# A change to a kernel

A Trainium2 kernel in Tile for eight cores. Each change is traced through the code before it is run; then its result is given, and at the end why.

## The inputs

From the reference program:

~~~python
kernel_name = 'mk_prb_d1_jaxref_r4_7d77a6'
~~~

The reference program's inputs, by name, type and shape, before any split over the cores:

~~~text
L0_attn_queries: bfloat16 [4, 1024, 256]
L0_attn_Wq: bfloat16 [256, 1024]
L0_attn_Wkv: bfloat16 [256, 2048]
L0_attn_Wout: bfloat16 [1024, 256]
L0_attn_bout: bfloat16 [256]
L0_ffn_w_gate: bfloat16 [704, 256]
L0_ffn_w_up: bfloat16 [704, 256]
L0_ffn_w_down: bfloat16 [256, 704]
~~~

## The kernel

This version passes the check below. Parts that the changes do not touch are left out, as marked.

~~~python
import numpy as np
from concourse import bass, mybir
from concourse.libnrt import (
    PhysicalAddress,
    get_dma_mask_from_physical,
    logical_to_physical_core_id,
)
from concourse.masks import make_identity
BF = mybir.dt.bfloat16
F32 = mybir.dt.float32
ALU = mybir.AluOpType
ACT = mybir.ActivationFunctionType
AX = mybir.AxisListType
ENG = mybir.EngineType
NTOK = 1024
HALF = 512
NP = 4
NKT = 8
RN22 = float(2.0**22)
SIXTH = float((1.0 + 2.0**-21) / 6.0)
GUARD_MID = float(127 << 23)
GUARD_DEV = float(96 << 23)
T0 = 16.9
ORDER = (
    117, 118, 110, 1, 6, 132, 112, 97, 4, 10, 17, 46, 125, 43, 2, 33, 12, 61, 45, 25, 26, 27, 28, 47, 135, 126,
    21, 22, 23, 24, 122, 19, 7, 9, 0, 5, 87, 3, 44, 111, 73, 15, 119, 8, 18, 14, 35, 36, 37, 38, 39, 40, 41, 42,
    29, 76, 11, 13, 98, 89, 16, 140, 141, 75, 85, 78, 50, 51, 52, 53, 31, 20, 91, 34, 48, 49, 32, 99, 65, 66, 67,
    68, 62, 60, 116, 104, 113, 54, 55, 56, 57, 64, 30, 100, 101, 102, 103, 138, 139, 114, 115, 120, 121, 133, 134,
    58, 63, 106, 107, 108, 109, 129, 80, 59, 79, 74, 130, 131, 69, 70, 71, 72, 86, 92, 123, 124, 77, 81, 82, 83,
    84, 105, 93, 94, 95, 96, 127, 128, 136, 137, 88, 90
)
DUE = (
    ((0, 1, 4, 5, 6, 7), -43.5),
    ((20, 21, 22, 25, 26, 27), -4.5),
    ((46, 47, 48), 11.5),
    ((55, 56, 57, 60, 61, 62), 1.0),
    ((63, 64, 65, 66, 67, 68, 71), -30.0),
    ((73, 74, 75, 76, 77, 78, 79, 80, 83), -0.5),
    ((98, 99, 100), -4.5),
    ((104, 105, 106, 109, 110, 111), -53.5),
    ((132, 133, 134, 135, 136, 137, 140), 56.5),
    ((143, 144, 145), -20.0),
    ((148, 149, 150), -12.5),
    ((151, 152, 153, 154, 155, 156, 157, 158, 161), 15.0),
    ((180, 181, 182, 183, 184, 185, 188), 3.5),
    ((193, 194, 195), 117.5),
    ((213, 214, 215, 216, 217, 218, 221), 74.0),
    ((224, 225, 226), -40.5),
    ((241, 242, 243, 244, 245, 246, 249), -25.0),
    ((252, 253, 254), -29.0),
    ((312,), 87.0),
)
ON = (
)
def input_shard_spec():
    return {
        "L0_attn_queries": (("core_a", "core_b"), None, None),
        "L0_ffn_w_gate": (("core_a", "core_b", "hbm"), None),
        "L0_ffn_w_up": (("core_a", "core_b", "hbm"), None),
        "L0_ffn_w_down": (("core_a", "core_b", "hbm"), None),
    }
def _rope_tables():
    inv = 1.0 / 10000.0 ** (np.arange(0, 32, 2, dtype=np.float32) / np.float32(32))
    ang = np.arange(NTOK, dtype=np.float32)[:, None] * inv[None, :].astype(np.float32)
    cos, sin = np.cos(ang).astype(np.float32), np.sin(ang).astype(np.float32)
    c = np.ones((64, NTOK), np.float32)
    s = np.zeros((64, NTOK), np.float32)
    c[0:32:2], c[1:32:2] = cos.T, cos.T
    s[0:32:2], s[1:32:2] = -sin.T, sin.T
    tab = np.stack([np.concatenate([c, c]), np.concatenate([s, s])], axis=1)
    return tab
class Op:
    def __init__(self, eng, cost, fn, deps=(), bg=None, lat=0.2, ring=None):
        self.eng, self.cost, self.fn, self.deps, self.bg, self.lat, self.ring = eng, cost, fn, list(deps), bg, lat, ring
        self.costs = eng if isinstance(eng, dict) else {"DVE": cost, "ACT": cost - 0.1} if eng == "any" else {eng: cost}
        self.end = None
        self.after = []
        self.readers = []
class Planner:
    def __init__(self, t0, rings):
        self.t = {e: t0 for e in ("PE", "DVE", "ACT", "Pool", "SP")}
        self.rings = {k: [[] for _ in range(n)] for k, n in rings.items()}
        self.fill, self.smm, self.pend = [], [], []
    def add(self, *a, **k):
        op = Op(*a, **k)
        (self.smm if op.ring == "s" else self.fill if op.eng == "PE" else self.pend).append(op)
        return op
    def ready(self, op, eng):
        t = self.t[eng]
        for d in op.deps:
            if d.end is None:
                return None
            t = max(t, d.end + (d.lat if d.eng_used != eng or eng != "PE" else 0))
        if op.ring:
            for d in self.rings[op.ring][0]:
                if d.end is None:
                    return None
                t = max(t, d.end + 0.1)
        if any(d.end is None for d in op.after):
            return None
        return t
    def emit(self, op, eng, start):
        if op.ring:
            r = self.rings[op.ring]
            r.pop(0)
            r.append(op.readers)
        op.eng_used = eng
        op.end = start + op.costs[eng]
        self.t[eng] = op.end
        op.fn(eng)
    def pick(self, eng):
        best = None
        bgs = None
        for op in self.pend:
            if eng not in op.costs:
                continue
            t = self.ready(op, eng)
            if t is None:
                continue
            if len(op.costs) > 1:
                t += 0.25 if eng == "ACT" else op.costs[eng] - min(op.costs.values())
            if op.bg is None:
                if best is None or t < best[0]:
                    best = (t, op)
            else:
                key = (max(t, self.t[eng] + 0.05), op.bg)
                if bgs is None or key < bgs[0]:
                    bgs = (key, op, t)
        if bgs and (best is None or bgs[2] + 0.5 * bgs[1].costs[eng] < best[0]):
            return bgs[2], bgs[1]
        return best
    def pick_pe(self):
        c = None
        for i, op in enumerate(self.fill[: self.window]):
            t = self.ready(op, "PE")
            if t is not None and (c is None or t + self.skip * i < c[2]):
                c = (t, op, t + self.skip * i)
        if self.smm:
            t = self.ready(self.smm[0], "PE")
            if t is not None and (c is None or t <= c[0] + self.s_bias):
                return t, self.smm[0]
        return c and c[:2]
    def keep_busy(self, t):
        a, r = self.t["PE"], self.rings["m"]
        n = int((t - a - 0.25) / 0.22)
        if n > 0 and all(d.end is not None and d.end <= a for slot in r for d in slot):
            r.pop(0)
            r.append([])
            self.idle(n)
    def run(self):
        while self.fill or self.smm or self.pend:
            c = []
            p = self.pick_pe()
            if p:
                c.append((p[0], 1, "PE", p[1]))
            for i, e in enumerate(("DVE", "ACT", "Pool", "SP")):
                p = self.pick(e)
                if p:
# ... lines 159 to 162 left out
            if self.smm and op is self.smm[0]:
                self.smm.remove(op)
                self.emit(op, eng, t + (0 if self.last_s else 0.2))
                self.last_s = True
            else:
                (self.fill if eng == "PE" else self.pend).remove(op)
                if eng == "PE":
                    self.last_s = False
                self.emit(op, eng, t)
def kernel(tc, ins, outs):
# ... lines 173 to 184 left out
    with ExitStack() as es:
        const = es.enter_context(tc.sbuf_pool(name="const", bufs=1))
        small = es.enter_context(tc.sbuf_pool(name="small", bufs=3))
        rope = es.enter_context(tc.sbuf_pool(name="rope", bufs=4))
        ptp = es.enter_context(tc.sbuf_pool(name="pt", bufs=2))
        ffn = es.enter_context(tc.sbuf_pool(name="ffn", bufs=2))
        ffn1 = es.enter_context(tc.sbuf_pool(name="ffn1", bufs=1))
        dram = es.enter_context(tc.tile_pool(name="dram", bufs=1, space=bass.MemoryType.DRAM))
        psS = es.enter_context(tc.psum_pool(name="psS", bufs=3))
        psM = es.enter_context(tc.psum_pool(name="psM", bufs=2))
        xt = const.tile([128, 8, 256], BF, name="xt")
        wq = const.tile([128, 2, 512], BF, name="wq")
        wk = const.tile([128, 2, 512], BF, name="wk")
        wv = const.tile([128, 2, 512], BF, name="wv")
        tab = const.tile([128, 2, NTOK], BF, name="tab")
        wf = const.tile([128, 3, 176], BF, name="wf")
        bo = const.tile([128, 256], BF, name="bo")
        wo = const.tile([128, 2, 4, 256], BF, name="wo")
        def load_x(eng, t, n, sel):
            eng.dma_start(
                out=xt[:, t : t + n, :],
                in_=x_in[0, bass.ds(sel * HALF + (t % 4) * 128, n * 128), :].rearrange("(t p) d -> p t d", p=128),
            )
        wcols = lambda w, o: w[:, bass.ds(hh * 512 + o, 512)].rearrange("(c p) n -> p c n", p=128)
        with tc.manual_schedule(engines={ENG.SP, ENG.Activation}):
            eps = const.tile([128, 1], F32, name="eps")
            nc.vector.memset(eps[:], 1e-5)
            zeros = const.tile([128, 512], BF, name="zeros")
            nc.vector.memset(zeros[:], 0.0)
            load_x(nc.sync, 0, 2, oth)
            load_x(nc.scalar, 2, 2, oth)
            warm = const.tile([128, 1], F32, name="warm")
            nc.scalar.activation(out=warm[:], in_=eps[:], func=ACT.Sqrt)
            nc.sync.dma_start(out=wk[:], in_=wcols(wkv_in, 0))
            nc.sync.dma_start(out=wq[:], in_=wcols(wq_in, 0))
            nc.sync.dma_start(out=tab[:, :, 0:512], in_=table[:, :, bass.ds(oth * HALF, HALF)])
            load_x(nc.sync, 4, 4, hh)
            nc.scalar.dma_start(out=wv[:], in_=wcols(wkv_in, 1024))
            nc.sync.dma_start(out=tab[:, :, 512:1024], in_=table[:, :, bass.ds(hh * HALF, HALF)])
            for i, w in enumerate((wg_in, wu_in, wd_in)):
                nc.sync.dma_start(out=wf[:, i, :], in_=w[:, :].flatten().rearrange("(p f) -> p f", p=128))
            nc.sync.dma_start(out=bo[:], in_=bo_in[None, :].broadcast_to((128, 256)))
            nc.sync.dma_start(out=wo[:, 0], in_=wo_in[bass.ds(hh * 512, 512), :].rearrange("(c p) n -> p c n", p=128))
            nc.sync.dma_start(out=wo[:, 1], in_=wo_in[bass.ds(oth * 512, 512), :].rearrange("(c p) n -> p c n", p=128))
        ident = const.tile([128, 128], BF, name="ident")
        make_identity(nc, ident[:])
        V = const.tile([128, NKT, 8, 65], BF, name="V")
        nc.gpsimd.memset(V[:, :, :, 64:65], 1.0)
        ones = const.tile([128, 1], BF, name="ones")
        nc.gpsimd.memset(ones[:], 1.0)
        fin = [const.tile([128, w], BF, name=f"fin{b}") for b, w in enumerate((512, 256, 260))]
        every = [const.tile([128, 8, w], BF, name=f"every{b}") for b, w in enumerate((512, 256))]
        last = [const.tile([64, 8, 260], BF, name=f"last{i}") for i in range(2)]
        nc.gpsimd.memset(fin[2][:, 256:260], 0.0)
        wqs = const.tile([128, 2, 128], BF, name="wqs")
        wks = const.tile([128, 2, 128], BF, name="wks")
        def swap_cols(eng, dst, src):
            a, b_ = (t.rearrange("p c (n two) -> p c n two", two=2) for t in (src, dst))
            for j in range(2):
                eng.tensor_copy(out=b_[:, :, :, j], in_=a[:, :, :, 1 - j])
        swap_cols(nc.gpsimd, wks[:], wk[:, :, 0:128])
        swap_cols(nc.gpsimd, wqs[:], wq[:, :, 0:128])
        mv = const.tile([128, 8, 2], F32, name="mv")
        rstd = const.tile([128, 8], F32, name="rstd")
        nb = const.tile([128, 8], F32, name="nb")
        xn = const.tile([128, 8, 256], BF, name="xn")
        xnT = const.tile([128, 2, NTOK], BF, name="xnT")
        def ln_stats(ts):
            sts = []
            for t in ts:
                sts.append(small.tile([128, 6], F32, name=f"st{t % 4}"))
                nc.vector.bn_stats(out=sts[-1][:], in_=xt[:, t, :])
            for t, st in zip(ts, sts):
                nc.vector.bn_aggr(out=mv[:, t, :], in_=st[:])
        def ln_rstd(b, neg):
            bs = slice(b * 4, b * 4 + 4)
            sd = small.tile([128, 4], F32, name="sd")
            nc.scalar.activation(out=sd[:], in_=mv[:, bs, 1], func=ACT.Sqrt, bias=eps[:])
            nc.vector.reciprocal(out=rstd[:, bs], in_=sd[:])
            if neg:
                nc.vector.scalar_tensor_tensor(out=nb[:, bs], in0=mv[:, bs, 0], scalar=-1.0, in1=rstd[:, bs], op0=ALU.mult, op1=ALU.mult)
        def ln_xn(t, eng):
            if eng is nc.scalar:
                nc.scalar.activation(out=xn[:, t, :], in_=xt[:, t, :], func=ACT.Identity, scale=rstd[:, t : t + 1], bias=nb[:, t : t + 1])
            else:
                eng.tensor_scalar(
                    out=xn[:, t, :], in0=xt[:, t, :], scalar1=mv[:, t, 0:1], scalar2=rstd[:, t : t + 1],
                    op0=ALU.subtract, op1=ALU.mult,
                )
        def job_xT(tp, act):
            ps = psM.tile([128, 2, 2, 128], BF, name="m", tag="m")
            for i in range(2):
                for c in range(2):
                    nc.tensor.transpose(out=ps[:, c, i, :], in_=xn[:, tp * 2 + i, c * 128 : c * 128 + 128], identity=ident[:])
            (nc.scalar.copy if act else nc.vector.tensor_copy)(
                out=xnT[:, :, tp * 256 : tp * 256 + 256], in_=ps[:].rearrange("p c i q -> p c (i q)")
            )
        pl = Planner(T0, {"m": 2, "s": 3})
        pl.window, pl.s_bias, pl.skip, pl.last_s = 57, -0.05, 0.01, False
        add = pl.add
        def idle(n):
            ps = mtile([128, 512], F32)
            for _ in range(n):
                nc.tensor.matmul(ps[:], lhsT=zeros[:, 0:128], rhs=zeros[:], start=True, stop=True)
        pl.idle = idle
        E = {"DVE": nc.vector, "ACT": nc.scalar, "Pool": nc.gpsimd, "SP": nc.sync}
        def copy(eng, out, in_):
            (nc.scalar.copy if eng == "ACT" else nc.vector.tensor_copy)(out=out, in_=in_)
        def mtile(shape, dt):
            return psM.tile(shape, dt, name="m", tag="m")
        QT = const.tile([128, NP, NTOK], BF, name="QT")
        KT = const.tile([128, NP, NTOK], BF, name="KT")
        done = {}
        def proj(ps, w, sl):
            for c in range(2):
                nc.tensor.matmul(ps, lhsT=w[:, c, :], rhs=xnT[:, c, sl], start=c == 0, stop=c == 1)
        def qk0(name, w, ws, dst, qb, deps):
            sl = slice(qb * 512, qb * 512 + 512)
            d = {}
            def mm(i, m):
                def f(_):
                    d["ps", i] = mtile([128, 512], F32)
                    proj(d["ps", i][:], m, sl)
                return f
            def t1(_):
                d["t1"] = rope.tile([128, 512], BF, name="t1")
                nc.vector.tensor_tensor(out=d["t1"][:], in0=d["ps", 0][:], in1=tab[:, 0, sl], op=ALU.mult)
            def ev(eng):
                d["t2"] = rope.tile([128, 512], BF, name="t2")
                copy(eng, d["t2"][:], d["ps", 1][:])
            def t2(_):
                nc.vector.tensor_tensor(out=d["t2"][:], in0=d["t2"][:], in1=tab[:, 1, sl], op=ALU.mult)
            def ad(_):
                nc.vector.tensor_tensor(out=dst[:, 0, sl], in0=d["t1"][:], in1=d["t2"][:], op=ALU.add)
            a = add("PE", 0.5, mm(0, w[:, :, 0:128]), deps, ring="m")
            b_ = add("PE", 0.5, mm(1, ws), deps, ring="m")
            o1 = add("DVE", 0.6, t1, [a])
            o2 = add("ACT", 0.48, ev, [b_])
            a.readers, b_.readers = [o1], [o2]
            o3 = add("DVE", 0.34, t2, [o2])
            done[name, 0, qb] = add("DVE", 0.34, ad, [o1, o3])
        def qk(name, w, dst, p, qb, due):
            sl = slice(qb * 512, qb * 512 + 512)
            d = {}
            def mm(_):
                d["ps"] = mtile([128, 512], F32)
                proj(d["ps"][:], w[:, :, p * 128 : p * 128 + 128], sl)
            def ev(eng):
                d["raw"] = rope.tile([128, 512], BF, name="raw")
                copy(eng, d["raw"][:], d["ps"][:])
            def sw(_):
                d["sw"] = rope.tile([128, 512], BF, name="sw")
                r2, s2 = (t[:].rearrange("(n two) f -> n two f", two=2) for t in (d["raw"], d["sw"]))
                for j in range(2):
                    nc.sync.dma_start(out=s2[:, j, :], in_=r2[:, 1 - j, :])
            def t1(eng):
                E[eng].tensor_tensor(out=dst[:, p, sl], in0=d["raw"][:], in1=tab[:, 0, sl], op=ALU.mult)
            def t2(eng):
                E[eng].tensor_tensor(out=d["sw"][:], in0=d["sw"][:], in1=tab[:, 1, sl], op=ALU.mult)
            def ad(eng):
                E[eng].tensor_tensor(out=dst[:, p, sl], in0=dst[:, p, sl], in1=d["sw"][:], op=ALU.add)
            a = add("PE", 0.5, mm, [xTop[2 * qb], xTop[2 * qb + 1]], ring="m")
            e = add("any", 0.58, ev, [a] + ringdep("rope"))
            a.readers = [e]
            dm = add("SP", 0.8, sw, [e], lat=2.3)
            o1 = add({"DVE": 0.34, "Pool": 1.11}, 0, t1, [e], bg=due)
            o2 = add({"DVE": 0.34, "Pool": 1.11}, 0, t2, [dm], bg=due)
            o3 = add({"DVE": 0.34, "Pool": 1.11}, 0, ad, [o1, o2], bg=due)
            used("rope", [o3])
            done[name, p, qb] = o3
        rings = {"rope": [[]] * 4}
        def ringdep(k):
            return list(rings[k][0])
        def used(k, ops):
            rings[k] = rings[k][1:] + [ops]
        def v(kt):
            d = {}
            def mm(_):
                d["ps"] = mtile([128, 512], F32)
                for c in range(2):
                    nc.tensor.matmul(d["ps"][:], lhsT=xnT[:, c, kt * 128 : kt * 128 + 128], rhs=wv[:, c, :], start=c == 0, stop=c == 1)
            def ev(eng):
                copy(eng, V[:, kt, :, 0:64], d["ps"][:].rearrange("p (h d) -> p h d", d=64))
            a = add("PE", 0.5, mm, [xTop[kt // 2]], ring="m")
            a.readers = [add("any", 0.58, ev, [a])]
            done["V", kt] = a.readers[0]
        def xT(tp):
            d = {}
            def mm(_):
                d["ps"] = mtile([128, 2, 2, 128], BF)
                for i in range(2):
                    for c in range(2):
                        nc.tensor.transpose(out=d["ps"][:, c, i, :], in_=xn[:, tp * 2 + i, c * 128 : c * 128 + 128], identity=ident[:])
            def ev(eng):
                copy(eng, xnT[:, :, tp * 256 : tp * 256 + 256], d["ps"][:].rearrange("p c i q -> p c (i q)"))
            a = add("PE", 0.3, mm, [xnop[tp * 2], xnop[tp * 2 + 1]], ring="m")
            xTop[tp] = add("any", 0.4, ev, [a])
            a.readers = [xTop[tp]]
        def quant(src, dst, n, deps, due):
            nb_ = n // 16
            P = 128
# ... lines 386 to 388 left out
            def f1(_):
                d["am"] = small.tile([P, nb_], F32, name="q_am")
                nc.vector.tensor_reduce(out=d["am"][:], in_=blk(src()), axis=AX.X, op=ALU.max, apply_absolute_value=True)
            def f2(_):
                d["sc"] = small.tile([P, nb_], F32, name="q_sc")
                nc.vector.tensor_scalar(out=d["sc"][:], in0=d["am"][:], scalar1=SIXTH, scalar2=1e-12, op0=ALU.mult, op1=ALU.max)
            def f3(_):
                d["rs"] = small.tile([P, nb_], F32, name="q_rs")
                nc.vector.reciprocal(out=d["rs"][:], in_=d["sc"][:])
            def f4(eng):
                d["v"] = ffn.tile([P, n], F32, name="q_v")
                E[eng].tensor_tensor(out=blk(d["v"][:]), in0=blk(src()), in1=rsb(d["rs"]), op=ALU.mult)
            def f5(eng):
                d["c"] = ffn.tile([P, n], F32, name="q_c")
                if eng == "ACT":
                    nc.scalar.activation(out=d["c"][:], in_=d["v"][:], func=ACT.Abs)
                    return
                nc.vector.tensor_scalar(
                    out=d["c"][:].bitcast(mybir.dt.int32), in0=d["v"][:].bitcast(mybir.dt.int32), scalar1=0x7FFFFFFF,
                    scalar2=None, op0=ALU.bitwise_and,
                )
            def f6(_):
                nc.vector.tensor_scalar(out=d["c"][:], in0=d["c"][:], scalar1=1.0, scalar2=RN22, op0=ALU.max, op1=ALU.mult)
            def f7(_):
                nc.gpsimd.tensor_tensor(out=d["v"][:], in0=d["v"][:], in1=d["c"][:], op=ALU.add)
            def f8(_):
                nc.gpsimd.tensor_tensor(out=d["v"][:], in0=d["v"][:], in1=d["c"][:], op=ALU.subtract)
            def f9(eng):
                E[eng].tensor_tensor(out=blk(dst()), in0=blk(d["v"][:]), in1=rsb(d["sc"]), op=ALU.mult)
# ... lines 418 to 420 left out
            o = add("DVE", 0.05 + 0.43 * m, f3, [o], bg=due)
            dp = {"DVE": 0.05 + 1.08 * m, "Pool": 2.4 * m}
            o = add(dp, 0, f4, [o] + ringdep("q"), bg=due)
            o = add({"DVE": 0.05 + 0.57 * m, "ACT": 0.2 + 0.72 * m}, 0, f5, [o], bg=due)
            o = add("DVE", 0.05 + 0.57 * m, f6, [o], bg=due)
            o = add("Pool", 2.4 * m, f7, [o])
            o = add("Pool", 2.4 * m, f8, [o])
            o = add(dp, 0, f9, [o], bg=due)
            used("q", [o])
            return o
        rings["q"] = [[]] * 2
        wqd = const.tile([128, 528], BF, name="wqd")
        wdr = dram.tile([3, 22528], BF, name="wdr")
        wrow = const.tile([88, 2, 256], BF, name="wrow")
        wdrow = const.tile([32, 768], BF, name="wdrow")
        nc.gpsimd.memset(wdrow[:, 704:768], 0.0)
        wmine = const.tile([128, 544], BF, name="wmine")
        wall = const.tile([128, 8, 544], BF, name="wall")
        def ffn_weights(deps, due):
            o = quant(lambda: wf[:].rearrange("p a b -> p (a b)"), lambda: wqd[:], 528, deps, due)
            d = {}
            def bounce(_):
                nc.sync.dma_start(out=wdr[:, :].rearrange("a (p f) -> p a f", p=128), in_=wqd[:].rearrange("p (a f) -> p a f", a=3))
                nc.sync.dma_start(out=wrow[:], in_=wdr[0:2, :].rearrange("a (p f) -> p a f", p=88))
                nc.sync.dma_start(out=wdrow[:, 0:704], in_=wdr[2, :].rearrange("(p f) -> p f", p=32))
            def mm(_):
                ps = d["ps"] = mtile([128, 1024], BF)
                for i in range(2):
                    for c in range(2):
                        o_ = (i * 2 + c) * 88
                        nc.tensor.transpose(out=ps[:, o_ : o_ + 88], in_=wrow[:, i, c * 128 : c * 128 + 128], identity=ident[0:88, 0:88])
                for c in range(6):
                    o_ = 352 + c * 32
                    nc.tensor.transpose(out=ps[:, o_ : o_ + 32], in_=wdrow[:, c * 128 : c * 128 + 128], identity=ident[0:32, 0:32])
            def ev(eng):
                copy(eng, wmine[:], d["ps"][:, 0:544])
            def send(_):
                with tc.collective(replica_groups=groups, shared_outs=[wall[:]], sems=1) as cc:
                    (recv,) = cc.sems
                    inc = cc.remote_dma_broadcast_einops(wall[:], wmine[:], remote_sem=recv, repeat="R p f -> S p R f")
                    cc.wait_inc(recv, inc, acquire=[wall[:]])
            o = add("SP", 0.3, bounce, [o], lat=5.5)
            done["wrow"] = o
            def finish():
                a = add("PE", 0.5, mm, [done["wrow"]], ring="m")
                e = add("any", 0.5, ev, [a])
                a.readers = [e]
                done["wall"] = add("Pool", 0.3, send, [e], lat=5.0)
            return finish
        blocks = [(p, o, n) for o, n in ((0, 512), (512, 256), (768, 128), (896, 128)) for p in range(NP)]
        OTX = const.tile([128, NP * 512 + 32], BF, name="OTX")
        ORX = const.tile([128, NP * 512 + 32], BF, name="ORX")
        split = lambda t: t[:, 0 : NP * 512].rearrange("p (a q) -> p a q", a=NP)
        RC = [const.tile([128, 32], F32, name=f"RC{q}") for q in range(2)]
        nc.gpsimd.memset(RC[1][:], 1.0)
        OT = [split(OTX), const.tile([128, NP, 512], BF, name="OT1")]
        OR = split(ORX)
# ... lines 478 to 483 left out
        def pt(i):
            j, u0 = PT[i]
            return pt_tile[j][:, u0:8]
        def scores(i):
# ... lines 488 to 490 left out
            for u in range(NKT // per):
                d = {}
                def mm(_, u=u, d=d):
                    s = d["s"] = psS.tile([128, 2, 512], F32, name="s")
                    for j in range(per):
                        kt = u * per + j
                        for h in range(2):
                            r = slice(h * 64, h * 64 + 64)
                            nc.tensor.matmul(
                                s[:, h, j * nq : j * nq + nq], lhsT=KT[r, p, kt * 128 : kt * 128 + 128], rhs=QT[r, p, q0 : q0 + nq],
                                start=True, stop=True, tile_position=(h * 64, 0),
                            )
                def ex(_, u=u, d=d):
                    if PT[i][0] not in pt_tile:
                        pt_tile[PT[i][0]] = ptp.tile([128, NKT, 2, 512], BF, name="PT")
                    nc.scalar.activation(out=pt(i)[:, u], in_=d["s"][:], func=ACT.Exp, scale=0.125)
                deps = [done["K", p, (u * per) // 4], done["Q", p, q0 // 512]]
                a = add("PE", 0.28, mm, deps, ring="s")
                old = [o for b in pt_blocks.get(PT[i][0] - 2, []) for o in pvop[b]] if u == 0 and PT[i][1] == 0 else []
                e = add("ACT", 0.905, ex, [a] + old)
                a.readers = [e]
                e.after = exps["all"][-1:]
                exps["all"].append(e)
                exps[i, u] = e
        def pv_mm(ps, i, h, qt, kt, start, stop):
            p, q0, nq = blocks[i]
            per = 512 // nq
            o = (kt % per) * nq + qt * 128
            nc.tensor.matmul(ps, lhsT=pt(i)[:, kt // per, h, o : o + 128], rhs=V[:, kt, 2 * p + h, :], start=start, stop=stop)
        def pv(i):
            blk = blocks[i]
            p, q0, nq = blk
            n = nq // 128
            qb, o = q0 // 512, (q0 % 512) // 128
            pvop[i] = []
            nops = []
            banks = [[0], [1]] if n == 4 else [[0, 1]]
            ng = min(4, 2 * n)
            for heads in banks:
                nh = len(heads)
                d = {}
                groups_ = [(h, qt) for h in heads for qt in range(n)]
                def mm(_, g=0, d=d, groups_=groups_, heads=heads, nh=nh):
                    if g == 0:
                        d["ps"] = mtile([128, nh, n, 65], F32)
                    h, qt = groups_[g]
                    for kt in range(NKT):
                        pv_mm(d["ps"][:, h - heads[0], qt, :], i, h, qt, kt, kt == 0, kt == NKT - 1)
                def nrm(_, d=d, heads=heads, nh=nh):
                    ps = d["ps"]
                    if blk not in On:
                        On[blk] = small.tile([128, 4, 128], BF, name="On")
                    rec = RC[qb][:].rearrange("p (a h t) -> p a h t", a=NP, h=2)[:, p, heads[0] : heads[0] + nh, o : o + n]
                    nc.vector.reciprocal(out=rec, in_=ps[:, :, :, 64])
                    nc.vector.tensor_tensor(
                        out=On[blk][:, 0:n, heads[0] * 64 : heads[0] * 64 + nh * 64].rearrange("p t (h d) -> p h t d", h=nh),
                        in0=ps[:, :, :, 0:64], in1=rec.unsqueeze(3).broadcast_to((128, nh, n, 64)), op=ALU.mult,
                    )
                first = None
                for g in range(ng):
                    f = lambda e_, g=g, mm=mm: mm(e_, g)
                    deps = ([exps[i, u] for u in range(8 * nq // 512)] + [done["V", kt] for kt in range(NKT)]) if g == 0 else [last]
                    last = add("PE", 0.3, f, deps, ring="m" if g == 0 else None)
                    first = first or last
                    pvop[i].append(last)
                nop = add("DVE", 0.37 + 0.045 * ng, nrm, [last])
                first.readers = [nop]
                nops.append(nop)
            d2 = {}
            def tr(_):
                d2["ps"] = mtile([128, 512], BF)
                for qt in range(n):
                    nc.tensor.transpose(out=d2["ps"][:, qt * 128 : qt * 128 + 128], in_=On[blk][:, qt, :], identity=ident[:])
            def ev(eng):
                copy(eng, OT[qb][:, p, q0 % 512 : q0 % 512 + nq], d2["ps"][:, 0:nq])
            def finish():
                a = add("PE", 0.07 * n, tr, nops, ring="m")
                e = add("any", 0.1 + 0.07 * n, ev, [a])
                a.readers = [e]
                done["OT", i] = e
            return finish
        def exchange():
            def cp(_):
                nc.vector.tensor_copy(out=OTX[:, NP * 512 :], in_=RC[0][:])
            def send(_):
                with tc.collective(replica_groups=groups, shared_outs=[ORX[:]], sems=2) as cc:
                    recv, passed = cc.sems
                    met = cc.remote_sem_update_broadcast(passed).ins
                    for arm in tc.SwitchCoreId([ENG.Pool], n=512):
                        rank = arm.logical % 8
                        lp = arm.logical - rank + (rank ^ 1)
                        pd = logical_to_physical_core_id(lp, arm.node_id_4, trn_type="TRN2")
                        mask = get_dma_mask_from_physical(arm.pa.phys, pd)
                        pa = PhysicalAddress.from_phys(pd)
                        cc.remote_dma_fused([
                            bass.RemoteDMATransfer(
                                dma_engine_mask=mask, srcs=[OTX[:]],
                                dsts=[bass.Dst(ORX[:], rid=pa.rid, pnc=pa.pnc, write_sem=recv.sem)],
                                alu_op=bass.HOSTGEN_ALU_COPY,
                            )
                        ])
                    cc.wait_inc(recv, 16, acquire=[ORX[:]])
                    cc.wait_inc(passed, met.remote_sem_inc(), acquire=[ORX[:]])
            o = add("DVE", 0.1, cp, [done["OT", 3]])
            done["OR"] = add("Pool", 0.3, send, [o], lat=5.0)
        xq = const.tile([128, 4, 256], BF, name="xq")
        xqT = const.tile([128, 2, 512], BF, name="xqT")
        acc = const.tile([128, 4, 256], F32, name="acc")
        hq = [const.tile([128, 768], BF, name=f"hq{t}") for t in range(2)]
        for t in range(2):
            nc.gpsimd.memset(hq[t][:, 704:768], 0.0)
        hT = const.tile([128, 2, 6, 128], BF, name="hT")
        def xquant(tp, due):
            d = {}
            def f(i):
                def g(eng):
                    if i == 0:
                        d["x"] = ffn.tile([128, 2, 256], F32, name="xnf")
                    t = 4 + tp * 2 + i
                    if eng == "ACT":
                        nc.scalar.activation(out=d["x"][:, i, :], in_=xt[:, t, :], func=ACT.Identity, scale=rstd[:, t : t + 1], bias=nb[:, t : t + 1])
                        return
                    nc.vector.tensor_scalar(
                        out=d["x"][:, i, :], in0=xt[:, t, :], scalar1=mv[:, t, 0:1], scalar2=rstd[:, t : t + 1],
                        op0=ALU.subtract, op1=ALU.mult,
                    )
                return g
            def ac(i):
                def g(_):
                    t = tp * 2 + i
                    nc.gpsimd.tensor_tensor(out=acc[:, t, :], in0=xt[:, 4 + t, :], in1=bo[:], op=ALU.add)
                return g
            a0 = add("DVE", 0.33, f(0), [done["K", 0, 1]], bg=due)
            a1 = add("DVE", 0.33, f(1), [a0], bg=due)
            o = quant(lambda: d["x"][:].rearrange("p t d -> p (t d)"),
                      lambda: xq[:, tp * 2 : tp * 2 + 2, :].rearrange("p t d -> p (t d)"), 512, [a1], due)
            for i in range(2):
                done["acc0", tp * 2 + i] = add("Pool", 0.63, ac(i), [o])
            d2 = {}
            def mm(_):
                d2["ps"] = mtile([128, 2, 2, 128], BF)
                for i in range(2):
                    for c in range(2):
                        nc.tensor.transpose(out=d2["ps"][:, c, i, :], in_=xq[:, tp * 2 + i, c * 128 : c * 128 + 128], identity=ident[:])
            def ev(eng):
                copy(eng, xqT[:, :, tp * 256 : tp * 256 + 256], d2["ps"][:].rearrange("p c i q -> p c (i q)"))
            def finish():
                a = add("PE", 0.3, mm, [o], ring="m")
                a.readers = [add("any", 0.4, ev, [a])]
                done["xqT", tp] = a.readers[0]
            return finish
        hf = {}
        def gu(t, j):
            d = {}
            def mm(name, off):
                def f(_):
                    ps = d[name] = mtile([128, 352], F32)
                    for c in range(2):
                        nc.tensor.matmul(
                            ps[:], lhsT=xqT[:, c, t * 128 : t * 128 + 128],
                            rhs=wall[:, j * 4 : j * 4 + 4, off + c * 88 : off + c * 88 + 88], start=c == 0, stop=c == 1,
                        )
                return f
            def th(_):
                d["th"] = ffn.tile([128, 352], F32, name="th")
                nc.scalar.activation(out=d["th"][:], in_=d["g"][:], func=ACT.Tanh, scale=0.5)
            def ha(_):
                d["ha"] = ffn.tile([128, 352], F32, name="ha")
                nc.vector.scalar_tensor_tensor(out=d["ha"][:], in0=d["th"][:], scalar=1.0, in1=d["g"][:], op0=ALU.add, op1=ALU.mult)
            def hm(_):
                if t not in hf:
                    hf[t] = ffn.tile([128, 704], F32, name="hf")
                nc.vector.scalar_tensor_tensor(
                    out=hf[t][:, j * 352 : j * 352 + 352], in0=d["ha"][:], scalar=0.5, in1=d["u"][:], op0=ALU.mult, op1=ALU.mult
                )
            a = add("PE", 0.34, mm("g", 0), [done["wall"], done["xqT", t // 2]], ring="m")
            b_ = add("PE", 0.34, mm("u", 176), [a], ring="m")
            o1 = add("ACT", 0.36, th, [a])
            o2 = add("DVE", 0.44, ha, [o1])
            o3 = add("DVE", 0.44, hm, [o2, b_] + ringdep("hf"))
            a.readers, b_.readers = [o2], [o3]
            done["hf", t, j] = o3
        rings["hf"] = [[]] * 2
        def hquant(t, due):
            done["hq", t] = quant(lambda: hf[t][:], lambda: hq[t % 2][:, 0:704], 704,
                                  [done["hf", t, 0], done["hf", t, 1]] + ([done["hT", t - 2]] if t >= 2 else []), due)
            used("hf", [done["hq", t]])
        def htr(t):
            d = {}
            def mm(_):
                d["ps"] = mtile([128, 6, 128], BF)
                for c in range(6):
                    nc.tensor.transpose(out=d["ps"][:, c, :], in_=hq[t % 2][:, c * 128 : c * 128 + 128], identity=ident[:])
            def ev(eng):
                copy(eng, hT[:, t % 2], d["ps"][:])
            a = add("PE", 0.45, mm, [done["hq", t]] + ([done["down", t - 2]] if t >= 2 else []), ring="m")
            a.readers = [add("any", 0.55, ev, [a])]
            done["hT", t] = a.readers[0]
        def down(t):
            d = {}
            def mm(_):
                ps = d["ps"] = mtile([128, 256], F32)
                for c in range(6):
                    nc.tensor.matmul(ps[:], lhsT=hT[:, t % 2, c, :], rhs=wall[:, :, 352 + c * 32 : 384 + c * 32], start=c == 0, stop=c == 5)
            def ad(_):
                nc.vector.tensor_tensor(out=acc[:, t, :], in0=d["ps"][:], in1=acc[:, t, :], op=ALU.add)
            a = add("PE", 0.8, mm, [done["hT", t]], ring="m")
            a.readers = [add("DVE", 0.34, ad, [a, done["acc0", t]])]
            done["down", t] = a.readers[0]
        osrc = [(1, OR, p) for p in range(NP)] + [(0, OT[1], p) for p in range(NP)]
        def out_mm(ps, t, ks):
            for k in ks:
                o, src, p = osrc[k]
                nc.tensor.matmul(ps, lhsT=src[:, p, t * 128 : t * 128 + 128], rhs=wo[:, o, p, :], start=k == 0, stop=k == 7)
        def outp(t):
            d = {}
            def mm(_):
                d["ps"] = mtile([128, 256], F32)
                out_mm(d["ps"][:], t, range(8))
            def ad(_):
                nc.vector.tensor_tensor(out=fin[max(t - 1, 0)][:, t % 2 * 256 * (t < 2) : t % 2 * 256 * (t < 2) + 256], in0=d["ps"][:], in1=acc[:, t, :], op=ALU.add)
            a = add("PE", 1.1, mm, [done["OR"], done["down", t]] + [done["OT", i] for i in (range(4, 8) if t < 2 else range(8, 12))], ring="m")
            a.readers = [add("DVE", 0.34, ad, [a])]
            done["fin", t] = a.readers[0]
        def gather(b):
            with tc.collective(replica_groups=groups, shared_outs=[every[b][:]], sems=1) as cc:
                (recv,) = cc.sems
                inc = cc.remote_dma_broadcast_einops(every[b][:], fin[b][:], remote_sem=recv, repeat="R p f -> S p R f")
                cc.wait_inc(recv, inc, acquire=[every[b][:]])
        def gather_last():
            with tc.collective(replica_groups=groups, shared_outs=[t[:] for t in last], sems=2) as cc:
                inc = [
                    cc.remote_dma_broadcast_einops(t[:], fin[2][i * 64 : i * 64 + 64, :], remote_sem=cc.sems[i], repeat="R p f -> S p R f")
                    for i, t in enumerate(last)
                ]
                for i, t in enumerate(last):
                    cc.wait_inc(cc.sems[i], inc[i], acquire=[t[:]])
        o_view = out[:, :, :].rearrange("b (h t p) d -> p t (b h) d", h=2, p=128)
        def store0():
            for r in range(8):
                nc.sync.dma_start(out=o_view[:, 0:2, r], in_=every[0][:, r, :].rearrange("p (t d) -> p t d", d=256))
        def store1():
            nc.sync.dma_start(out=o_view[:, 2, 0], in_=fin[1][:])
            nc.sync.dma_start(out=o_view[:, 2, 1:8], in_=every[1][:, 1:8, :])
        def store2():
            nc.sync.dma_start(out=o_view[:, 3, 0], in_=fin[2][:, 0:256])
            for i, eng in enumerate((nc.sync, nc.scalar)):
                eng.dma_start(out=o_view[i * 64 : i * 64 + 64, 3, 1:8], in_=last[i][:, 1:8, 0:256])
        def last_tile():
            d = {}
            def pvm(kts):
                def f(_):
                    if kts[0] == 0:
                        d["pv"] = mtile([128, 2, 65], F32)
                    for kt in kts:
                        for h in range(2):
                            nc.tensor.matmul(
                                d["pv"][:, h, :], lhsT=pt(15)[:, kt // 4, h, kt % 4 * 128 : kt % 4 * 128 + 128], rhs=V[:, kt, 6 + h, :],
                                start=kt == 0 and h == 0, stop=kt == NKT - 1, skip_group_check=True,
                            )
                return f
            def nrm(_):
                d["on"] = small.tile([128, 4, 128], BF, name="On")
                nc.vector.reciprocal(out=last_rec, in_=d["pv"][:, :, 64])
                nc.vector.tensor_tensor(
                    out=d["on"][:, 0, :].rearrange("p (h d) -> p h d", h=2), in0=d["pv"][:, :, 0:64],
                    in1=last_rec.unsqueeze(2).broadcast_to((128, 2, 64)), op=ALU.mult,
                )
            def tr(_):
                d["tr"] = mtile([128, 128], BF)
                nc.tensor.transpose(out=d["tr"][:], in_=d["on"][:, 0, :], identity=ident[:])
            def ev(_):
                nc.vector.tensor_copy(out=OT[1][:, NP - 1, 384:512], in_=d["tr"][:])
            def om(ks):
                def f(_):
                    if ks[0] == 0:
                        d["po"] = psS.tile([128, 2, 512], F32, name="s")
                    out_mm(d["po"][:, 0, 0:256], 3, ks)
                return f
            def ad(_):
                nc.vector.tensor_tensor(out=fin[2][:, 0:256], in0=d["po"][:, 0, 0:256], in1=acc[:, 3, :], op=ALU.add)
            c = add("PE", 0.9, om(range(6)), [done["OR"], done["OT", 12], done["OT", 13], pl.smm[-1]], ring="s")
            pl.smm.remove(c)
            pl.fill.append(c)
            c6 = add("PE", 0.15, om([6]), [c, done["OT", 14]])
            a = add("PE", 0.3, pvm(range(4)), [exps[15, 0]] + [done["V", kt] for kt in range(NKT)], ring="m")
            b = add("PE", 0.3, pvm(range(4, 8)), [a, exps[15, 1]])
# ... lines 778 to 781 left out
            t.readers = [e]
            g = add("DVE", 0.4, lambda _: guard_most(), [done["OR"], done["OT", 14]], bg=99)
            n.after = [g]
            add("DVE", 0.1, lambda _: guard_last(), [e])
            c7 = add("PE", 0.15, om([7]), [c6, e])
            c.readers = [add("DVE", 0.34, ad, [c7, done["down", 3]])]
            pl.goal = c.readers[0]
        dev = const.tile([128, 2, 32], F32, name="dev")
        last_rec = RC[1][:].rearrange("p (a h t) -> p a h t", a=NP, h=2)[:, NP - 1, :, 3]
        def guard_most():
            nc.vector.tensor_scalar(
                out=dev[:, 0, :], in0=ORX[:, NP * 512 :].bitcast(mybir.dt.int16), scalar1=GUARD_MID / 65536, scalar2=65536.0,
                op0=ALU.subtract, op1=ALU.mult,
            )
            nc.vector.tensor_scalar(
                out=dev[:, 1, :], in0=RC[1][:].bitcast(mybir.dt.int32), scalar1=GUARD_MID, scalar2=None, op0=ALU.subtract,
            )
            nc.vector.tensor_reduce(out=fin[2][:, 258:259], in_=dev[:].rearrange("p a b -> p (a b)"), axis=AX.X, op=ALU.max, apply_absolute_value=True)
        def guard_last():
            nc.vector.tensor_scalar(
                out=fin[2][:, 256:258], in0=last_rec.bitcast(mybir.dt.int32), scalar1=GUARD_MID, scalar2=None, op0=ALU.subtract,
            )
        def dummy():
            ps = psS.tile([128, 2, 512], F32, name="s")
            nc.tensor.matmul(ps[:, 0, :], lhsT=zeros[:, 0:128], rhs=zeros[:], start=True, stop=True)
        with tc.manual_schedule(engines={ENG.PE, ENG.DVE, ENG.Activation, ENG.SP}):
# ... lines 808 to 813 left out
            for i in range(12):
                dummy()
            job_xT(0, False)
            job_xT(1, False)
            xTop, xnop = {}, {}
            for tp in range(2):
# ... lines 820 to 822 left out
            def sq(_):
                nonlocal_sd["sd"] = small.tile([128, 4], F32, name="sd")
                nc.scalar.activation(out=nonlocal_sd["sd"][:], in_=mv[:, 4:8, 1], func=ACT.Sqrt, bias=eps[:])
                nc.scalar.activation(out=warm[:], in_=eps[:], func=ACT.Exp)
# ... lines 827 to 829 left out
            def rc(_):
                nc.vector.reciprocal(out=rstd[:, 4:8], in_=nonlocal_sd["sd"][:])
                nc.vector.scalar_tensor_tensor(out=nb[:, 4:8], in0=mv[:, 4:8, 0], scalar=-1.0, in1=rstd[:, 4:8], op0=ALU.mult, op1=ALU.mult)
# ... lines 833 to 908 left out
            outp(1)
            g0 = add("Pool", 0.3, lambda _: gather(0), [done["fin", 0], done["fin", 1]], lat=6)
            add("SP", 0.3, lambda _: store0(), [g0])
            down(3)
# ... lines 913 to 924 left out
            outp(2)
            g1 = add("Pool", 0.3, lambda _: gather(1), [done["fin", 2]], lat=4)
            add("SP", 0.3, lambda _: store1(), [g1])
            scores(13)
# ... lines 929 to 936 left out
            last_tile()
            pl.fill = [pl.fill[i] for i in ORDER]
            for steps, due in DUE:
                for i in steps:
                    pl.pend[i].bg = due
            for i, eng in ON:
                pl.pend[i].costs = {eng: pl.pend[i].costs[eng]}
            pl.run()
            gather_last()
            store2()
        bad = const.tile([64, 2], F32, name="bad")
        for i, t in enumerate(last):
            nc.vector.tensor_reduce(out=bad[:, i : i + 1], in_=t[:, :, 256:260], axis=AX.XY, op=ALU.max, apply_absolute_value=True)
        bad16 = const.tile([64, 2], BF, name="bad16")
        nc.vector.tensor_scalar(out=bad16[:], in0=bad[:], scalar1=GUARD_DEV, scalar2=None, op0=ALU.is_gt)
        psb = psM.tile([1, 1], F32, name="m", tag="m")
        for i in range(2):
            nc.tensor.matmul(psb[:], lhsT=bad16[:, i : i + 1], rhs=ones[0:64, :], start=i == 0, stop=i == 1)
        cnt = const.tile([1, 1], mybir.dt.int32, name="cnt")
        nc.vector.tensor_copy(out=cnt[:], in_=psb[:])
        unsafe = nc.values_load(cnt[0:1, 0:1], min_val=0, max_val=1024)
        def slow_pair(p):
# ... lines 959 to 964 left out
            for i, dst, halves in ((0, QT, (1,)), (1, KT, (0, 1))):
                ws = (wqs, wks)[i]
                swap_cols(nc.vector, ws[:], w3[i])
                for hf_ in halves:
                    sl = slice(hf_ * 512, hf_ * 512 + 512)
                    tt = []
                    for k, w in enumerate((w3[i], ws)):
                        ps = psM.tile([128, 512], F32, name="m", tag="m")
                        proj(ps[:], w, sl)
                        tt.append(rope.tile([128, 512], BF, name=f"t{k + 1}"))
                        nc.vector.tensor_tensor(out=tt[k][:], in0=ps[:], in1=tab[:, k, sl], op=ALU.mult)
                    nc.vector.tensor_tensor(out=dst[:, 0, sl], in0=tt[0][:], in1=tt[1][:], op=ALU.add)
            for g in range(2):
                ps = psM.tile([128, 4, 128], F32, name="m", tag="m")
# ... lines 979 to 985 left out
            for t in range(4):
                on = small.tile([128, 4, 128], BF, name="On")[:, 0, :]
                for h in range(2):
                    r = slice(h * 64, h * 64 + 64)
                    s = psS.tile([128, 2, 512], F32, name="s")
# ... lines 991 to 995 left out
                    mx = small.tile([128, 1], F32, name="mx")
                    nc.vector.tensor_reduce(out=mx[:], in_=s[:].rearrange("p a b -> p (a b)"), axis=AX.X, op=ALU.max)
                    nc.vector.tensor_scalar(out=mx[:], in0=mx[:], scalar1=-0.125, scalar2=None, op0=ALU.mult)
                    pt = ptp.tile([128, NKT, 2, 512], BF, name="PT")
                    pr = pt[:, 0, :, :].rearrange("p a b -> p (a b)")
                    nc.scalar.activation(out=pr, in_=s[:].rearrange("p a b -> p (a b)"), func=ACT.Exp, scale=0.125, bias=mx[:])
                    ps = psM.tile([128, 1024], BF, name="m", tag="m")
# ... lines 1003 to 1006 left out
                    pv = psM.tile([128, 65], F32, name="m", tag="m")
                    for kt in range(NKT):
                        nc.tensor.matmul(pv[:], lhsT=pq[:, kt * 128 : kt * 128 + 128], rhs=V[:, kt, h, :], start=kt == 0, stop=kt == NKT - 1)
                    rc = small.tile([128, 1], F32, name="rc")
                    nc.vector.reciprocal(out=rc[:], in_=pv[:, 64:65])
                    nc.vector.tensor_scalar(out=on[:, r], in0=pv[:, 0:64], scalar1=rc[:], scalar2=None, op0=ALU.mult)
                ps = psM.tile([128, 128], BF, name="m", tag="m")
                nc.tensor.transpose(out=ps[:], in_=on, identity=ident[:])
                ot = OT[1][:, 0, t * 128 : t * 128 + 128]
                nc.vector.tensor_copy(out=ot, in_=ps[:])
                pf = psM.tile([128, 256], F32, name="m", tag="m")
                nc.tensor.matmul(pf[:], lhsT=ot, rhs=wo3, start=True, stop=True)
                nc.vector.tensor_tensor(out=acc[:, t, :], in0=pf[:], in1=acc[:, t, :], op=ALU.add)
        with tc.If(unsafe > 0):
            with tc.For_i(0, 2 * NP, 1) as p:
                slow_pair(p)
            for b, (t, n) in enumerate(((0, 2), (2, 1), (3, 1))):
# ... lines 1024 to 1031 left out
~~~

## The check

Each version is built for the chip and then run in the instruction-level simulator with its race detector on. The run must end, and the outputs must be finite and agree with the reference within bounds. A version can fail by a data race, a semaphore race, a deadlock, NaN or inf, wrong values, a read of memory that it has not written, or a refusal by the build. The simulator fills memory that was never written with NaN and refuses most reads of bytes that still belong to an earlier tile. Tile gives a tile its slot at its first write; tiles of one tag take their slots in the order in which the code first writes them, while other ready work may be reordered; a deadlock over slots is found when the kernel is built. The race detector takes semaphore waits and drains, with what follows from them, as order. Queue order serves between TensorE's matmuls and transposes, except in the row-tile case below; on another engine it does not order a compute instruction's write after an earlier compute instruction's read, whatever the distance. It also counts as data races, when nothing orders them, two engines on one PSUM bank and 32-partition quadrant, reads included; two matmuls from different row tiles of one tiling mode into one bank and quadrant; and two Pool instructions in which different Q7 cores both read or both write the same 16 partitions, the cores being counted from each operand's start partition. A wait on an engine's compute instruction covers its earlier compute instructions. Most reads of SBUF or PSUM bytes last written under another tensor's name are refused, padding included.

## Change 1, to the kernel above

~~~diff
--- before.py
+++ after.py
@@ -22,35 +22,44 @@
 GUARD_DEV = float(96 << 23)
 T0 = 16.9
 ORDER = (
-    117, 118, 110, 1, 6, 132, 112, 97, 4, 10, 17, 46, 125, 43, 2, 33, 12, 61, 45, 25, 26, 27, 28, 47, 135, 126,
-    21, 22, 23, 24, 122, 19, 7, 9, 0, 5, 87, 3, 44, 111, 73, 15, 119, 8, 18, 14, 35, 36, 37, 38, 39, 40, 41, 42,
-    29, 76, 11, 13, 98, 89, 16, 140, 141, 75, 85, 78, 50, 51, 52, 53, 31, 20, 91, 34, 48, 49, 32, 99, 65, 66, 67,
-    68, 62, 60, 116, 104, 113, 54, 55, 56, 57, 64, 30, 100, 101, 102, 103, 138, 139, 114, 115, 120, 121, 133, 134,
-    58, 63, 106, 107, 108, 109, 129, 80, 59, 79, 74, 130, 131, 69, 70, 71, 72, 86, 92, 123, 124, 77, 81, 82, 83,
-    84, 105, 93, 94, 95, 96, 127, 128, 136, 137, 88, 90
+    61, 4, 1, 132, 9, 17, 43, 110, 112, 33, 39, 40, 41, 42, 122, 105, 10, 46, 129, 19, 2, 7, 21, 22, 23, 24, 73,
+    116, 6, 0, 85, 97, 65, 66, 67, 68, 5, 15, 99, 133, 134, 8, 12, 125, 45, 18, 3, 16, 111, 117, 118, 14, 47, 35,
+    36, 37, 38, 29, 13, 11, 135, 106, 107, 108, 109, 25, 26, 27, 28, 138, 139, 123, 124, 78, 31, 126, 91, 75, 44,
+    130, 131, 50, 51, 52, 53, 63, 20, 136, 137, 76, 87, 100, 101, 102, 103, 140, 141, 98, 48, 60, 119, 49, 34, 32,
+    64, 89, 86, 54, 55, 56, 57, 79, 58, 30, 62, 104, 80, 59, 74, 114, 115, 127, 128, 69, 70, 71, 72, 92, 113, 77,
+    81, 82, 83, 84, 93, 94, 95, 96, 120, 121, 88, 90
 )
 DUE = (
-    ((0, 1, 4, 5, 6, 7), -43.5),
-    ((20, 21, 22, 25, 26, 27), -4.5),
-    ((46, 47, 48), 11.5),
-    ((55, 56, 57, 60, 61, 62), 1.0),
-    ((63, 64, 65, 66, 67, 68, 71), -30.0),
-    ((73, 74, 75, 76, 77, 78, 79, 80, 83), -0.5),
-    ((98, 99, 100), -4.5),
-    ((104, 105, 106, 109, 110, 111), -53.5),
+    ((0, 1, 4, 5, 6, 7), -43.0),
+    ((20, 21, 22, 25, 26, 27), -45.0),
+    ((46, 47, 48), -9.5),
+    ((55, 56, 57, 60, 61, 62), 22.5),
+    ((63, 64, 65, 66, 67, 68, 71), -26.0),
+    ((73, 74, 75, 76, 77, 78, 79, 80, 83), -19.0),
+    ((98, 99, 100), -20.0),
+    ((104, 105, 106, 109, 110, 111), -28.0),
     ((132, 133, 134, 135, 136, 137, 140), 56.5),
-    ((143, 144, 145), -20.0),
-    ((148, 149, 150), -12.5),
-    ((151, 152, 153, 154, 155, 156, 157, 158, 161), 15.0),
-    ((180, 181, 182, 183, 184, 185, 188), 3.5),
-    ((193, 194, 195), 117.5),
-    ((213, 214, 215, 216, 217, 218, 221), 74.0),
-    ((224, 225, 226), -40.5),
-    ((241, 242, 243, 244, 245, 246, 249), -25.0),
-    ((252, 253, 254), -29.0),
-    ((312,), 87.0),
+    ((143, 144, 145), 5.0),
+    ((148, 149, 150), -30.5),
+    ((151, 152, 153, 154, 155, 156, 157, 158, 161), 61.0),
+    ((180, 181, 182, 183, 184, 185, 188), 33.0),
+    ((193, 194, 195), 124.5),
+    ((213, 214, 215, 216, 217, 218, 221), 82.5),
+    ((224, 225, 226), -30.5),
+    ((241, 242, 243, 244, 245, 246, 249), -46.0),
+    ((252, 253, 254), -24.5),
+    ((312,), 97.5),
 )
 ON = (
+    (7, "DVE"), (17, "DVE"), (18, "ACT"), (21, "Pool"), (22, "DVE"), (26, "Pool"), (27, "Pool"), (43, "ACT"), (44,
+    "ACT"), (46, "Pool"), (47, "Pool"), (48, "DVE"), (49, "ACT"), (50, "DVE"), (51, "DVE"), (52, "DVE"), (53,
+    "DVE"), (55, "Pool"), (57, "Pool"), (60, "DVE"), (61, "DVE"), (62, "Pool"), (67, "DVE"), (79, "ACT"), (83,
+    "Pool"), (98, "DVE"), (99, "Pool"), (101, "DVE"), (105, "DVE"), (106, "Pool"), (107, "ACT"), (110, "DVE"),
+    (112, "DVE"), (135, "DVE"), (144, "Pool"), (145, "Pool"), (146, "DVE"), (150, "DVE"), (156, "DVE"), (157,
+    "DVE"), (184, "DVE"), (188, "DVE"), (190, "DVE"), (191, "DVE"), (194, "DVE"), (195, "DVE"), (217, "DVE"),
+    (221, "DVE"), (222, "DVE"), (232, "DVE"), (233, "ACT"), (244, "DVE"), (245, "DVE"), (249, "DVE"), (252,
+    "DVE"), (253, "DVE"), (260, "DVE"), (261, "DVE"), (268, "DVE"), (282, "DVE"), (286, "ACT"), (290, "DVE"),
+    (294, "DVE")
 )
 def input_shard_spec():
     return {
@@ -280,7 +289,7 @@
                 out=xnT[:, :, tp * 256 : tp * 256 + 256], in_=ps[:].rearrange("p c i q -> p c (i q)")
             )
         pl = Planner(T0, {"m": 2, "s": 3})
-        pl.window, pl.s_bias, pl.skip, pl.last_s = 57, -0.05, 0.01, False
+        pl.window, pl.s_bias, pl.skip, pl.last_s = 121, -0.05, 0.01, False
         add = pl.add
         def idle(n):
             ps = mtile([128, 512], F32)
@@ -591,7 +600,7 @@
                         ])
                     cc.wait_inc(recv, 16, acquire=[ORX[:]])
                     cc.wait_inc(passed, met.remote_sem_inc(), acquire=[ORX[:]])
-            o = add("DVE", 0.1, cp, [done["OT", 3]])
+            o = add("DVE", 0.1, cp, [done["OT", i] for i in range(NP)])
             done["OR"] = add("Pool", 0.3, send, [o], lat=5.0)
         xq = const.tile([128, 4, 256], BF, name="xq")
         xqT = const.tile([128, 2, 512], BF, name="xqT")
~~~

### Trace

1. The diff, hunk by hunk.
 - `ORDER`: a new priority list over `pl.fill`, the TensorE work whose outputs use tag `m` (2 banks) and, for the output sum of `last_tile`, tag `s`.
 - `DUE`: same index groups, new background priorities; touches vector, Pool and ACT issue order.
 - `ON`: formerly empty, now pins 63 `pl.pend` ops to one engine.
 - `pl.window`: 57 becomes 121.
 - `exchange`: `cp` now waits for `done["OT", 0..3]`, formerly only 3. It touches OTX, RC[0] and ORX.

2. Is `ORDER` still a permutation? The rows hold 27, 27, 25, 25, 26 and 12 entries, 142 in all. By decade: 0-9, 10-19 and 20-29 appear once each; 30-39 has 30, 31, 32, 33, 34, 35-38, 39; 60-69 has 60 to 64, 65-68, 69; 110-119 has 110 to 119; the top is 136-141. No index repeats or drops, so every fill op is kept.

3. Can the new order break a chain on TensorE? `pick_pe` uses `ready`, which returns None while any `d.end is None`. Block 1's second-head run 39-42 now precedes 35-38, but the heads use separate `d` dictionaries and separate `mtile` outputs. Inside a run, `deps ... else [last]` keeps g=0, 1, 2, 3 in order. Each group has `start` at kt 0 and `stop` at kt 7 before the next group in that bank starts, so a bank-wide clearing of bits, as the Trainium skill's PSUM page describes, hits only finished sums.

4. Tag `m`. An op with `ring="m"` is emitted only when `self.rings["m"][0]` readers all have an end, and then appends its own readers. With 2 entries and `bufs=2`, the third tile's matmul follows the readers of the first in emission order. `keep_busy` checks all slots before adding an idle tile. Reordering keeps this, so no first write asks for a bank whose release is still unwritten.

5. Tag `s`. The score tiles leave `smm` in list order, and op c of `last_tile` depends on `pl.smm[-1]`, so its tile follows every score. The six ops at the tail fit 136-141. c6 depends on c and c7 on c6, which closes the output sum whatever their priority.

6. Window 121. `self.fill[: self.window]` only offers more candidates; the ring and dependency tests still apply. Could the plan stall because the needed op lies beyond 121? The last 21 initially are from 71, 72, 92 onwards (second head of block 3, blocks 4, 5, 10). They slide in as earlier ops are removed. An op early enough to block all of the first 121 would have to be among these late blocks, which gate only later scores and tails. Far more than 21 earlier projections and pv ops run without them. No stall follows.

7. PT slots. `old` makes a new PT's first exp wait for all `pvop` of the blocks two PT tiles back. Block 2's exp thus follows both heads of block 0, even though 25-28 sits behind 106-109 in the list. Ops 106-109 need exps of a later PT, which themselves need the earlier runs. The two-slot pool holds.

8. The `On` tiles: tag `On` has 3 slots and the planner has no ring for them. Could a fourth be written before a transpose frees one? An `On` is live from the first nrm to `tr`. Step 7 allows partly done heads in two PT tiles only, so an excess needs delayed transposes. For one-tile blocks the pairs 114-115, 117-118, 120-121, 123-124, 127-128, 130-131, 133-134 suggest transposes at 116, 119, 122, 125, 129, 132, 135; most have high priority (132 fourth, 122, 129, 116 early). 119 lies later. The calls in lines 833-908 are left out, so the remaining transposes cannot be placed; this stays an unproved risk of a deadlock rather than a finding.

9. Rope slots. `e` depends on `ringdep("rope")`, the o3 four adds earlier. Each residue class has at most one live pair, so `raw` and `sw` have at most 4 live tiles in any order, matching `bufs=4`.

10. Quant tiles. `q_v` and `q_c` follow `ringdep("q")`, two classes, `bufs=2`. `q_am`, `q_sc` and `q_rs` have 3 slots and no ring. Live at worst: weights, xquant 0, xquant 1 makes three; any hquant needs `wall` and `xqT` 0, so the first two are done; then xquant 1, hquant 0 and 1 make three; hquant 2 needs xqT of pair 1 and, through `ringdep("hf")`, hquant 0. Three suffice.

11. `th` and `ha` have 2 slots. Their g and u banks share tag `m`; three g ops without a u between would hold three `ha` tiles. b_ is ready once a is emitted and the readers in `self.rings["m"][0]` have an end, but which indices these are is not shown.

12. `ON` indices. Setting `{eng: pl.pend[i].costs[eng]}` needs the key. Group 73-80, 83 is a0, a1, f1 to f6, f9: 79 is f5 (ACT allowed), 83 is f9 (Pool allowed). Group 63-68, 71: 67 is f5 on DVE. 156 and 157 are f4 and f5; 184 is f5, 188 is f9; 244, 245, 249 are f4, f5, f9. Triples such as 20-22 and 55-57 are t1, t2, ad, where Pool and DVE both exist; 18, 44, 107 fall two before a triple, the `any` evacuation, with ACT. No Pool pin falls outside a triple or f9. Others pinned to DVE or ACT, such as 7 and 290, rest partly on left-out lines.

13. Do the pins bring an illegal operand? Pool t1, t2 and ad read `raw`, `sw`, `tab`, `dst`, all SBUF. Pool f9 reads SBUF too. All start at partition 0 over 128 rows, so each Q7 core meets its own 16 partitions. The PSUM evacuations are pinned to DVE or ACT only.

14. `exchange`. `send` reads all of `OTX[:]`, written by four `ev` copies and `cp`. With 69-72 very late and trs reordered, OT 3 might precede OT 0, 1 or 2; the old dependency would then write `send` ahead of a copy. `[done["OT", i] for i in range(NP)]` closes that: all four copies, and the RC[0] reciprocals before them, are emitted first. These four entries exist, since `done["OT", 3]` comes from the same `finish`.

15. Other readers of several blocks. `outp` lists `range(4, 8)` or `range(8, 12)` in full; `om(range(6))` lists 12 and 13, `om([6])` lists 14, `om([7])` has e. `guard_most` lists only OR and OT 14; if it were emitted before an earlier block's reciprocal it would see 1.0 or an older value, which weakens the guard without altering an output here. `gather(0)` lists fin 0 and 1.

16. Weighing. The riskiest new access is the early remote read of OTX, closed by the widened dependency list. The unproved places are the three `On` slots and the `ha` slots, either of which would show as a slot deadlock at build. No printed line leads to either, and the forecast is a pass.

Verdict before the run: it passes the check (chance of passing: 82 in 100).

### Result

The version passed the check.

## Why change 1 passed

A near version read memory that it had not written, or went out of bounds:

~~~text
concourse.bass_interp.WorkerFailure: Worker process crashed during simulation: 5 (exit code 1), 8 (exit code 1)
Worker 5 raised RuntimeError: Attempt to read data for sbuf tensor OTX_195 (id: 41) accessed memory that's partially uninitialized
(The other workers' errors are in this exception's `raised`, and on stderr.)
~~~

From that version to this one (the hunks that bear on the fault; one other is left out):

~~~diff
--- before.py
+++ after.py
@@ -23,42 +23,42 @@
 T0 = 16.9
 ORDER = (
-    62, 61, 106, 107, 108, 109, 1, 111, 9, 119, 91, 117, 118, 25, 26, 27, 28, 129, 4, 125, 6, 5, 113, 110, 97, 21,
-    22, 23, 24, 10, 73, 2, 17, 8, 76, 78, 19, 75, 12, 7, 3, 0, 46, 11, 65, 66, 67, 68, 99, 43, 104, 33, 135, 15,
-    63, 14, 16, 112, 132, 45, 85, 29, 87, 32, 13, 18, 116, 122, 89, 133, 134, 31, 44, 20, 50, 51, 52, 53, 64, 48,
-    49, 35, 36, 37, 38, 47, 60, 79, 123, 124, 140, 141, 39, 40, 41, 42, 80, 34, 100, 101, 102, 103, 98, 54, 55,
-    56, 57, 58, 59, 74, 130, 131, 77, 105, 69, 70, 71, 72, 92, 120, 121, 81, 82, 83, 84, 127, 128, 30, 114, 115,
-    126, 93, 94, 95, 96, 86, 90, 88, 136, 137, 138, 139
+    61, 4, 1, 132, 9, 17, 43, 110, 112, 33, 39, 40, 41, 42, 122, 105, 10, 46, 129, 19, 2, 7, 21, 22, 23, 24, 73,
+    116, 6, 0, 85, 97, 65, 66, 67, 68, 5, 15, 99, 133, 134, 8, 12, 125, 45, 18, 3, 16, 111, 117, 118, 14, 47, 35,
+    36, 37, 38, 29, 13, 11, 135, 106, 107, 108, 109, 25, 26, 27, 28, 138, 139, 123, 124, 78, 31, 126, 91, 75, 44,
+    130, 131, 50, 51, 52, 53, 63, 20, 136, 137, 76, 87, 100, 101, 102, 103, 140, 141, 98, 48, 60, 119, 49, 34, 32,
+    64, 89, 86, 54, 55, 56, 57, 79, 58, 30, 62, 104, 80, 59, 74, 114, 115, 127, 128, 69, 70, 71, 72, 92, 113, 77,
+    81, 82, 83, 84, 93, 94, 95, 96, 120, 121, 88, 90
 )
 DUE = (
-    ((0, 1, 4, 5, 6, 7), -29.0),
-    ((20, 21, 22, 25, 26, 27), 23.0),
+    ((0, 1, 4, 5, 6, 7), -43.0),
+    ((20, 21, 22, 25, 26, 27), -45.0),
     ((46, 47, 48), -9.5),
-    ((55, 56, 57, 60, 61, 62), 19.0),
-    ((63, 64, 65, 66, 67, 68, 71), -92.5),
-    ((73, 74, 75, 76, 77, 78, 79, 80, 83), 10.0),
-    ((98, 99, 100), -14.0),
-    ((104, 105, 106, 109, 110, 111), -67.5),
-    ((132, 133, 134, 135, 136, 137, 140), 36.5),
-    ((143, 144, 145), -31.5),
-    ((148, 149, 150), -57.0),
-    ((151, 152, 153, 154, 155, 156, 157, 158, 161), 29.5),
-    ((180, 181, 182, 183, 184, 185, 188), 47.0),
-    ((193, 194, 195), 107.0),
+    ((55, 56, 57, 60, 61, 62), 22.5),
+    ((63, 64, 65, 66, 67, 68, 71), -26.0),
+    ((73, 74, 75, 76, 77, 78, 79, 80, 83), -19.0),
+    ((98, 99, 100), -20.0),
+    ((104, 105, 106, 109, 110, 111), -28.0),
+    ((132, 133, 134, 135, 136, 137, 140), 56.5),
+    ((143, 144, 145), 5.0),
+    ((148, 149, 150), -30.5),
+    ((151, 152, 153, 154, 155, 156, 157, 158, 161), 61.0),
+    ((180, 181, 182, 183, 184, 185, 188), 33.0),
+    ((193, 194, 195), 124.5),
     ((213, 214, 215, 216, 217, 218, 221), 82.5),
-    ((224, 225, 226), 30.5),
-    ((241, 242, 243, 244, 245, 246, 249), 39.0),
-    ((252, 253, 254), -39.5),
-    ((312,), 115.5),
+    ((224, 225, 226), -30.5),
+    ((241, 242, 243, 244, 245, 246, 249), -46.0),
+    ((252, 253, 254), -24.5),
+    ((312,), 97.5),
 )
 ON = (
-    (7, "ACT"), (17, "DVE"), (18, "ACT"), (20, "Pool"), (22, "Pool"), (23, "ACT"), (25, "DVE"), (26, "Pool"), (40,
-    "DVE"), (41, "DVE"), (42, "DVE"), (44, "DVE"), (46, "Pool"), (51, "ACT"), (52, "ACT"), (53, "DVE"), (61,
-    "DVE"), (62, "Pool"), (66, "DVE"), (67, "DVE"), (78, "Pool"), (79, "DVE"), (98, "Pool"), (99, "DVE"), (100,
-    "DVE"), (101, "ACT"), (102, "DVE"), (104, "DVE"), (109, "DVE"), (111, "Pool"), (114, "ACT"), (135, "DVE"),
-    (136, "DVE"), (141, "DVE"), (143, "DVE"), (144, "Pool"), (145, "DVE"), (148, "Pool"), (149, "DVE"), (150,
-    "DVE"), (156, "DVE"), (157, "DVE"), (161, "DVE"), (183, "Pool"), (184, "DVE"), (190, "DVE"), (194, "DVE"),
-    (195, "Pool"), (221, "Pool"), (224, "DVE"), (226, "DVE"), (233, "ACT"), (245, "DVE"), (249, "Pool"), (250,
-    "DVE"), (252, "DVE"), (253, "DVE"), (260, "DVE"), (268, "ACT"), (273, "ACT"), (282, "DVE"), (290, "ACT"),
-    (301, "DVE"), (305, "ACT"), (309, "ACT")
+    (7, "DVE"), (17, "DVE"), (18, "ACT"), (21, "Pool"), (22, "DVE"), (26, "Pool"), (27, "Pool"), (43, "ACT"), (44,
+    "ACT"), (46, "Pool"), (47, "Pool"), (48, "DVE"), (49, "ACT"), (50, "DVE"), (51, "DVE"), (52, "DVE"), (53,
+    "DVE"), (55, "Pool"), (57, "Pool"), (60, "DVE"), (61, "DVE"), (62, "Pool"), (67, "DVE"), (79, "ACT"), (83,
+    "Pool"), (98, "DVE"), (99, "Pool"), (101, "DVE"), (105, "DVE"), (106, "Pool"), (107, "ACT"), (110, "DVE"),
+    (112, "DVE"), (135, "DVE"), (144, "Pool"), (145, "Pool"), (146, "DVE"), (150, "DVE"), (156, "DVE"), (157,
+    "DVE"), (184, "DVE"), (188, "DVE"), (190, "DVE"), (191, "DVE"), (194, "DVE"), (195, "DVE"), (217, "DVE"),
+    (221, "DVE"), (222, "DVE"), (232, "DVE"), (233, "ACT"), (244, "DVE"), (245, "DVE"), (249, "DVE"), (252,
+    "DVE"), (253, "DVE"), (260, "DVE"), (261, "DVE"), (268, "DVE"), (282, "DVE"), (286, "ACT"), (290, "DVE"),
+    (294, "DVE")
 )
 def input_shard_spec():
@@ -601,5 +601,5 @@
                     cc.wait_inc(recv, 16, acquire=[ORX[:]])
                     cc.wait_inc(passed, met.remote_sem_inc(), acquire=[ORX[:]])
-            o = add("DVE", 0.1, cp, [done["OT", 3]])
+            o = add("DVE", 0.1, cp, [done["OT", i] for i in range(NP)])
             done["OR"] = add("Pool", 0.3, send, [o], lat=5.0)
         xq = const.tile([128, 4, 256], BF, name="xq")
~~~

The place most likely to break is the send of `OTX`. `remote_dma_fused` reads `srcs=[OTX[:]]`, the whole tile, which four `ev` copies (blocks 0 to 3, through `OT[0]`) and `cp` write. The planner calls each `op.fn` in the order it picks, and the send is held back only by the chain in `deps`. From the code, a copy that is emitted after the send cannot supply it.

`[done["OT", i] for i in range(NP)]` makes `cp` follow all four copies. Each copy follows its transpose, and the transpose follows the `nops` that write RC[0]. So every byte of `OTX` is written before `send`, whatever `ORDER` says.

The near version had `[done["OT", 3]]` and another `ORDER`. Its message names `OTX_195` as "partially uninitialized": `send` read the tile without at least one of the copies for blocks 0 to 2. Which block was late is not shown; the calls that tie the transposes to places in `ORDER` are among the left-out lines. `ORDER`, `DUE`, `ON` and the dependency all differ between the two versions, and no printed run isolates the dependency.

The kernel before change 1 also named only OT 3 and passed. There the planned order, not a dependency, must have put the other copies first.

On a chip. No chip run of this version is shown, and a pass in the simulator leaves that open.

The trace in hindsight. Step 14 decided it: it named the early read of `OTX` and the list that closes it, and the near version's message confirms that hazard. Its remark on 69-72 points the other way: if those are block 3's second head, as step 6 reads 71 and 72, their late place delays OT 3. Its reason that the four entries exist does not hold by itself either, since each block has its own `finish`; the build, which raised no missing key, settles that.

Step 6 is false in "The last 21 initially are from 71, 72, 92 onwards": the last 21 begin 127, 128, 69, 70, and only 17 entries run from 71 to the end. The conclusion of no stall stands, since the run ended.

The result settles the doubts of step 8 (`On`, three slots) and step 11 (`ha`): no slot deadlock arose in this order. Steps 3, 6, 7, 8, 12 and 14 read op roles from index patterns, as the calls are left out. Step 1 calls all the `DUE` priorities new, but the group that begins at 132 keeps 56.5.

To carry over. When a planner's priority list is reordered, check that each op reading a whole tile that nothing fills beforehand depends on every op that writes part of it; a dependency on only the last block holds just while the order happens to put that block last.
